# A change to a kernel

A Trainium2 kernel in raw Bass. Each change is traced through the code before it is run; then its result is given, and at the end why.

## The inputs

From the reference program:

~~~python
kernel_name = 'mk_early_fusion_d1_tok_img1024_r4_b2ac00'
~~~

The reference program's inputs, by name, type and shape:

~~~text
x: float32 [8, 256, 64, 2]
txt: float32 [8, 128, 256]
L0_tok_log_dt: float32 [256]
L0_tok_inv_A_real: float32 [256, 64]
L0_tok_A_imag: float32 [256, 64]
L0_tok_B_ri: float32 [256, 64, 2]
L0_attn_W_k: float32 [256, 256]
L0_attn_W_v: float32 [256, 256]
L0_attn_W_q: float32 [256, 256]
L0_ffn_router_w: float32 [8, 256]
L0_ffn_experts_bias: float32 [8]
L0_ffn_w1: float32 [8, 256, 512]
L0_ffn_w3: float32 [8, 256, 512]
L0_ffn_w2: float32 [8, 512, 256]
L0_ffn_sw1: float32 [1, 256, 512]
L0_ffn_sw3: float32 [1, 256, 512]
L0_ffn_sw2: float32 [1, 512, 256]
~~~

## The kernel

This version passes the check below. Parts that the changes do not touch are left out, as marked.

~~~python
from contextlib import ExitStack
import concourse.bass as bass
from concourse import mybir
from concourse.alu_op_type import AluOpType as ALU
F32 = mybir.dt.float32
I32 = mybir.dt.int32
ACT = mybir.ActivationFunctionType
AX_X = mybir.AxisListType.X
P = 128
LN_EPS = 1e-5
NORM_EPS = 1e-6
def early_fusion_kernel(nc, x, txt, log_dt, inv_A_real, A_imag, B_ri, W_k, W_v, W_q,
                        router_w, experts_bias, w1, w3, w2, sw1, sw3, sw2, out):
    T, H, N, _ = x.shape
    TXT = txt.shape[1]
    D = txt.shape[2]
    HH = H // P
    BT = (H + TXT) // P
    G = T * BT
    BLK = 8
    NB = D // BLK
    E, HID = router_w.shape[0], w1.shape[2]
    KF = D // P
# ... lines 24 to 26 left out
    CA = T * AP_
    NS = 2 * G + E - 1
    CG = G // 2
    CH = 16
    NCH = P // CH
    with ExitStack() as ctx:
        def sb(name, shape, dt=F32, c=ctx):
            return c.enter_context(nc.sbuf_tensor(name, shape, dt))
        def ps(name, shape, c=ctx):
            return c.enter_context(nc.psum_tensor(name, shape, F32))
        def sem(name):
            return ctx.enter_context(nc.semaphore(name))
        X = sb("X", [P, G, D])
        ident = sb("ident", [P, P])
        wT = sb("wT", [P, KF, 3 * D])
        rwT = sb("rwT", [P, KF, E])
# ... lines 43 to 48 stand in the diff
        logits = sb("logits", [P, G, E])
        tri = sb("tri", [P, P])
        ones = sb("ones", [P, P])
        iota = sb("iota", [P, P])
        row1 = sb("row1", [P, G])
        pad1 = sb("pad1", [P, 1])
        steps = sb("steps", [P, G])
        rk = sb("rk", [P, E])
# ... lines 57 to 76 left out
        Z = sb("Z", [P, BQ, P], c=ssm)
        ssm.close()
        scan = ExitStack()
        KVQ = sb("KVQ", [P, G, 3, D], c=scan)
        S = sb("S", [P, BT, NB, BLK, BLK], c=scan)
        tmp = sb("tmp", [P, BT, NB, BLK, BLK], c=scan)
        tq = sb("tq", [P, NB, BLK, BLK], c=scan)
        xn1 = sb("xn1", [P, BT, D], c=scan)
# ... lines 85 to 89 left out
        rn = sb("rn", [P, NN + BT], c=scan)
        dl = sb("dl", [P, D], c=scan)
        Sq = sb("Sq", [P, BT, D], c=scan)
        sl = sb("sl", [P, BT, D], c=scan)
        st2 = sb("st2", [P, 6], c=scan)
        xs = sb("xs", [P, BT, D], c=scan)
        ag = sb("ag", [P, 2], c=scan)
        mean2 = sb("mean2", [P, BT], c=scan)
        xn2 = sb("xn2", [P, BT, D], c=scan)
        xT2 = sb("xT2", [P, KF, P], c=scan)
# ... lines 100 to 104 left out
        WE = sb("WE", [P, E * EW])
# ... lines 106 to 109 left out
        route_mem = ExitStack()
        wt = sb("wt", [P, 2, G], c=route_mem)
        den2 = sb("den2", [P, G], c=route_mem)
        top = sb("top", [P, 2, G], c=route_mem)
        M = sb("M", [P, 2, G, E], c=route_mem)
        Mc = sb("Mc", [P, G, E], c=route_mem)
        va = sb("va", [P, G, E], c=route_mem)
        rb = sb("rb", [P, G], c=route_mem)
        cnt = sb("cnt", [P, 2, G, E], c=route_mem)
        pos = sb("pos", [P, G, E], c=route_mem)
        over = sb("over", [P, E, G], c=route_mem)
        ends = sb("ends", [P, 3, E], c=route_mem)
        sp_ = sb("slot_pos", [P, 2, G, E], c=route_mem)
# ... lines 123 to 129 stand in the diff
        e_f = sb("e_f", [1, NS], c=route_mem)
        route_mem.close()
        xg = sb("xg", [P, 2, D])
        gcol = [sb(f"gcol{r}", [P, 1], I32) for r in range(2)]
        scol = [sb(f"scol{r}", [P, 1], I32) for r in range(2)]
        xTe = sb("xTe", [P, 2, KF, P])
        sge = sb("sge", [P, 2, HID])
        ae = sb("ae", [P, 2, HID])
        aTe = sb("aTe", [P, 2, KH, P])
        ysc = sb("ysc", [P, 2, D])
        xn2_rows = nc.dram_tensor("xn2_rows", (G * P, D), F32).ap()
# ... lines 141 to 150 left out
        tp = ps("tp", [P, 2, D])
        pR = ps("pR", [P, 512])
        pkv = ps("pkv", [P, 2 * D])
        pq = ps("pq", [P, 512])
        pg = ps("pg", [P, HID])
        pu = ps("pu", [P, HID])
        pa = ps("pa", [P, KH, P])
# ... lines 158 to 169 stand in the diff
        block = ctx.enter_context(nc.Block())
        xv = X[:, :, :].rearrange("p (c q) (a b) -> p c q a b", q=BT, b=BQ)
        AHEAD, LAST_LAG = 2 * BT, 8
        def run_experts(eng, step):
            for n in range(4):
                step(n, n % 2)
            with eng.Fori(2, NS // 2 - 1) as h:
                for r in range(2):
                    step(2 * h + r, r, h)
            for n in range(NS // 2 * 2 - 2, NS + 1):
# ... lines 180 to 190 left out
        def _(sp):
# ... lines 192 to 200 left out
            sp.dma_start(xv_txt(X, BT), txt.rearrange("t p d -> p t d")).then_inc(s["ld_txt"], 16)
            sp.dma_start(sW13[:, 0], sw1[0].rearrange("(k p) n -> p k n", p=P)).then_inc(s["ld_sh"], 16)
            sp.dma_start(sW13[:, 1], sw3[0].rearrange("(k p) n -> p k n", p=P)).then_inc(s["ld_sh"], 16)
            sp.dma_start(sW2[:], sw2[0].rearrange("(k p) n -> p k n", p=P)).then_inc(s["ld_sh"], 16)
            def load_expert(e):
                for k, w in enumerate((w1, w3, w2)):
                    sp.dma_start(WE[:, e * EW + k * KF * HID:e * EW + (k + 1) * KF * HID].rearrange(
                        "p (k n) -> p k n", n=w.shape[2]), w[e].rearrange("(k p) n -> p k n", p=P)
                        ).then_inc(s["ld_we"], 16)
            def step(g, has, bt=None, t=None):
                b = g % BT if bt is None else bt
                if has(5):
                    i = g - 5
                    sp.wait_ge(s["xn2_ready"], i + 1)
                    rows = xn2_rows.rearrange("(g p) d -> p g d", p=P)[:, ix(i), :]
                    sp.dma_start(rows, xn2[:, (b - 5) % BT][:, None, :]).then_inc(s[f"xn2_st{(b - 5) % BT}"], 16)
# ... lines 217 to 229 left out
        def _(pool):
# ... lines 231 to 236 left out
            pool.affine_select(out=tri[:], in_=ones[:], compare_op=ALU.is_gt, fill=0.0, base=0,
                               pattern=[[1, P]], channel_multiplier=-1).then_inc(s["tables_ready"], 1)
            for table, pattern, base, per_row in ((iota, [[1, P]], 0, 0), (row1, [[P, G]], 1, 1),
                                                  (pad1, [[0, 1]], G * P + 1, 1), (steps, [[P, G]], 0, 0),
                                                  (rk, [[-1, E]], E, 0)):
                pool.iota(table[:], pattern=pattern, base=base, channel_multiplier=per_row,
                          allow_small_or_imprecise_dtypes=True).then_inc(s["tables_ready"], 1)
            n = 0
            for k, (A, top) in enumerate(doublings(Q, Pw, BQ, AP_)):
                m, w = top
                pool.wait_ge(s["q_pool_in"], k + 1)
                o = qt[:, 3, :, 0:w]
                pool.tensor_tensor(o, A[:, 1, :, 1:1 + w], A[:, 0, :, m:m + 1].to_broadcast([P, P, w]),
                                   ALU.mult).then_inc(s["pool_ssm"], 1)
                n += 1
                pool.wait_ge(s["pool_ssm"], n)
                pool.wait_ge(s["q_dve"], k + 1)
# ... lines 254 to 257 left out
            for j in range(NCH):
# ... lines 259 to 262 left out
                if j == 0:
                    pool.wait_ge(s["pool_ssm"], n)
                    pool.wait_ge(s["q_pool_in"], n // 2 + 1)
                pool.tensor_tensor(w4, d, pp, ALU.mult).then_inc(s["pool_ssm"], 1)
                n += 1
                pool.wait_ge(s["pool_ssm"], n)
                pool.wait_ge(s["w_in"], j + 1)
                if j >= 2:
                    pool.wait_ge(s["ssm_sum"], j - 1)
                pool.tensor_tensor(Wc[:, j % 2, 1], Wt[:, j % 2, 2], Wt[:, j % 2, 3], ALU.add
                                   ).then_inc(s["wi_ready"], 1)
            def step(g, has, bt=None, t=None):
                b = g % BT if bt is None else bt
                if has(-2):
                    kn(g + 2, (b + 2) % BT, (g + 2) // BT if t is None else t + (1 if b else 0))
                if has(0):
                    pool.wait_ge(s["tanh_done"], g + 1)
                    if gt(g, 0):
                        pool.wait_ge(s["sq_ready"], g)
                    q = KVQ[:, ix(g), 2].rearrange("p a (n j) -> p (a n) j", j=BLK)
                    pool.tensor_tensor(tq[:], S[:, b], q[:, :, None, :].to_broadcast([P, NB, BLK, BLK]),
                                       ALU.mult).then_inc(s["o_ready"], 1)
                if has(1):
# ... lines 286 to 291 stand in the diff
                k = KVQ[:, ix(i), 0].rearrange("p a (n j) -> p (a n) j", j=BLK)
                pool.tensor_tensor(k, k, rn[:, b * NB:(b + 1) * NB, None].to_broadcast([P, NB, BLK]), ALU.mult
                                   ).then_inc(s["kn_ready"], 1)
# ... lines 295 to 300 stand in the diff
                    pool.wait_ge(s["te_done"], n - 1)
                pool.sem_inc(s["gather_turn"], 1)
                pool.indirect_dma_start(out=xg[:, r], out_offset=None, in_=xn2_rows,
                                        in_offset=bass.IndirectOffsetOnAxis(ap=gcol[r][:], axis=0)
                                        ).then_inc(s[f"gathered{r}"], 16)
            for i in range(BT):
                pool.wait_ge(s[f"xn2_st{i}"], 16 * (G // BT))
            gather(0, 0, 0)
            gather(1, 1, 0)
            def expert(n, r, h=None):
                if not isinstance(n, int) or n + 2 < NS:
                    gather(n + 2, r, h)
                if 1 <= n <= NS if isinstance(n, int) else True:
# ... lines 314 to 320 left out
                    pool.indirect_dma_start(
                        out=row_sums, out_offset=bass.IndirectOffsetOnAxis(ap=scol[1 - r][:], axis=0),
                        in_=ysc[:, 1 - r], in_offset=None, compute_op=ALU.add).then_inc(s["scattered"], 16)
            run_experts(pool, expert)
        @block.scalar
        def _(act):
# ... lines 327 to 340 left out
            act.activation(wT[:].rearrange("p k (w o) -> p k w o", w=3), pW[:, :, :].rearrange(
                "p w (k o) -> p k w o", k=KF), ACT.Copy).then_inc(s["wt_copied"], 1)
            act.wait_ge(s["tr_done"], 1)
            act.activation(rwT[:], pA[:, 0, 0:KF * E].rearrange("p (k e) -> p k e", k=KF), ACT.Copy
                           ).then_inc(s["rwt_copied"], 1)
            for j in range(NCH):
                act.wait_ge(s["ssm_sum"], j + 1)
                act.activation(Z[:, :, j * CH:(j + 1) * CH].rearrange("p b h -> p h b"), pZ[:, j % 2], ACT.Copy
                               ).then_inc(s["z_copied"], 1)
            for j in range(BQ // 4):
                act.wait_ge(s["zt_done"], j + 1)
# ... lines 352 to 357 stand in the diff
                    act.wait_ge(s["proj_done"], i)
                act.activation(xT1[:], tp[:, 0].rearrange("p (k n) -> p k n", k=KF), ACT.Copy
                               ).then_inc(s["xt1_ready"], 1)
            def front2(i):
                act.wait_ge(s["proj_done"], i + 1)
                kvq = KVQ[:, ix(i)].rearrange("p a w d -> p (a w) d")
                act.activation(kvq[:, 0:2], pkv[:].rearrange("p (w d) -> p w d", w=2), ACT.Copy
                               ).then_inc(s["kvq_ready"], 1)
                act.activation(kvq[:, 2], pq[:, 0:D], ACT.Copy).then_inc(s["kvq_ready"], 1)
                if gt(i, 0):
                    act.wait_ge(s["n2_ready"], i)
                act.activation(ksq[:].rearrange("p n j -> p (n j)"), pkv[:, 0:D], ACT.Square
                               ).then_inc(s["ksq_ready"], 1)
            def root(n):
                act.wait_ge(s["n2_ready"], min(n * BT + BT, G) if isinstance(n, int) else n * BT + BT)
# ... lines 373 to 379 stand in the diff
                    act.wait_ge(s["nv_one"], 1)
                    root(0)
# ... lines 382 to 394 stand in the diff
                    root((g // BT if t is None else t) + 1)
                if has(3):
# ... lines 397 to 417 stand in the diff
                if has(1):
                    c = (b - 1) % BT
                    act.wait_ge(s["sq_ready"], g)
                    if gt(g, BT):
                        act.wait_ge(s["x2_ready"], g - BT)
                    act.activation(sl[:, c], Sq[:, c], ACT.Silu).then_inc(s["sl_ready"], 1)
            run(act, step)
            act.wait_ge(s["masks_ready"], 2)
            act.activation(wt[:, 1], den2[:], ACT.Exp).then_inc(s["exp2_done"], 1)
# ... lines 427 to 433 left out
            def expert(n, r, h=None):
                if not isinstance(n, int) or n < NS:
# ... lines 436 to 438 left out
                    act.activation(sge[:, r], pg[:], ACT.Silu).then_inc(s["sge_ready"], 1)
                if 1 <= n <= NS if isinstance(n, int) else True:
# ... lines 441 to 443 left out
                    act.activation(aTe[:, 1 - r], pa[:], ACT.Copy).then_inc(s["ate_ready"], 1)
# ... lines 445 to 448 left out
        def _(dve):
# ... lines 450 to 474 left out
            for k, (A, (m, w)) in enumerate(levels):
                if k == 0:
                    dve.wait_ge(s["q_pool_in"], 1)
# ... lines 478 to 480 left out
                if k > 0:
                    dve.wait_ge(s["pool_ssm"], 2 * k)
                    if A is not levels[k - 1][0]:
                        link(dve.tensor_copy(Pw[:, 0, :, 1], Q[:, 0, :, BQ]))
                        dve.tensor_scalar(Pw[:, 1, :, 1], Q[:, 1, :, BQ], -1.0, None, ALU.mult
                                          ).then_inc(s["q_pool_in"], 1)
                        dve.wait_ge(s["q_pool_in"], k + 1)
                dve.tensor_tensor(qt[:, 2, :, 0:w], ar, bi, ALU.mult).then_inc(s["q_dve"], 1)
# ... lines 489 to 494 left out
                if k + 1 < len(levels) and levels[k + 1][0] is A:
                    dve.wait_ge(s["pool_ssm"], 2 * k + 2)
                    dve.engine_nop().then_inc(s["q_pool_in"], 1)
                if k == 0:
                    pass
            dve.engine_nop().then_inc(s["q_pool_in"], 1)
# ... lines 501 to 503 left out
            for o, (re, im) in enumerate(((0, 1), (1, 2))):
# ... lines 505 to 507 left out
                dve.tensor_tensor(Dc[:, o], Dc[:, o], Dt[:, o], ALU.add).then_inc(s["dc_ready"], 1)
# ... lines 509 to 511 left out
            for j in range(NCH):
                sl_ = slice(j * CH, (j + 1) * CH)
                d = [Dc[:, r, sl_, :, None].to_broadcast([P, CH, T, AP_]) for r in range(2)]
                pp = [Pw[:, r, sl_, None, :].to_broadcast([P, CH, T, AP_]) for r in range(2)]
                w4 = [Wt[:, j % 2, i].rearrange("p h (c a) -> p h c a", a=AP_) for i in range(4)]
                if j >= 2:
                    dve.wait_ge(s["wi_ready"], j - 1)
                dve.tensor_tensor(w4[2], d[0], pp[1], ALU.mult).then_inc(s["w_in"], 1)
                link(dve.tensor_tensor(w4[0], d[0], pp[0], ALU.mult))
                link(dve.tensor_tensor(w4[1], d[1], pp[1], ALU.mult))
                if j >= 2:
# ... lines 523 to 550 stand in the diff
            def roots(n):
                dve.wait_ge(s["root_ready"], n + 1)
                dve.tensor_scalar(sd[:, 0:NN], sd[:, 0:NN], NORM_EPS, None, ALU.add).then_inc(s["eps_added"], 1)
                dve.wait_ge(s["eps_added"], n + 1)
                dve.reciprocal(rn[:], sd[:]).then_inc(s["rn_ready"], 1)
            dve.memset(nv[:], 1.0).then_inc(s["nv_one"], 1)
# ... lines 557 to 578 stand in the diff
                if has(3):
                    dve.wait_ge(s["st2_done"], g - 2)
# ... lines 581 to 592 stand in the diff
                    if gt(i, 0):
                        dve.wait_ge(s["at_done"], i)
                    dve.tensor_tensor(aa[:], sg[:], pu[:], ALU.mult).then_inc(s["m_done"], 1)
                if has(3):
                    c = (b - 3) % BT
                    dve.wait_ge(s["mv2_ready"], g - 2)
# ... lines 599 to 608 stand in the diff
                                      ALU.add).then_inc(s["logit_ready"], 1)
                if has(8):
                    i = g - 8
# ... lines 612 to 619 stand in the diff
                    if b == 1:
                        dve.wait_ge(s["root_ready"], ti + 2)
# ... lines 622 to 632 stand in the diff
                    if gt(g, BT):
# ... lines 634 to 647 stand in the diff
                    if b == 1:
                        dve.wait_ge(s["rn_ready"], ti + 2)
                    if gt(i, BT - 1):
                        dve.wait_ge(s["t2_done"], i - BT + 1)
                        dve.wait_ge(s[f"xn2_st{c}"], 16 * (ti - 2 + (1 if b == 2 else 0)))
                    dve.wait_ge(s["xs_copied"], i + 1)
                    dve.tensor_scalar(xn2[:, c], X[:, ix(i)].rearrange("p a d -> p (a d)"), mean2[:, c:c + 1],
                                      rn[:, NN + c:NN + c + 1], ALU.subtract, ALU.mult
                                      ).then_inc(s["xn2_ready"], 1)
                if has(2):
                    dve.wait_ge(s["x2_ready"], g - 1)
                    if has(3):
                        dve.wait_ge(s["mv2_ready"], g - 2)
                    dve.bn_stats(st2[:], xs[:, (b - 2) % BT]).then_inc(s["st2_done"], 1)
            run(dve, step)
            dve.wait_ge(s["tables_ready"], 7)
            dve.wait_ge(s["logit_ready"], G)
            full = [P, G, E]
            links = [0]
            def then(ins):
                links[0] += 1
                ins.then_inc(s["route"], 1)
                dve.wait_ge(s["route"], links[0])
# ... lines 671 to 681 left out
            dve.tensor_tensor(Mc[:], M[:, 0], M[:, 1], ALU.add).then_inc(s["masks_ready"], 1)
            dve.tensor_tensor(den2[:], top[:, 1], top[:, 0], ALU.subtract).then_inc(s["masks_ready"], 1)
            tot = pu[:, 0:G * E].rearrange("p (g e) -> p g e", e=E)
            before = pg[:, 0:G * E].rearrange("p (g e) -> p g e", e=E)
            dve.wait_ge(s["counts_done"], 1)
            then(dve.tensor_copy(cnt[:, 0], tot))
            c, d = 0, 1
            while d < G:
                dve.tensor_copy(cnt[:, 1 - c, 0:d], cnt[:, c, 0:d])
                then(dve.tensor_tensor(cnt[:, 1 - c, d:], cnt[:, c, d:], cnt[:, c, 0:G - d], ALU.add))
                c, d = 1 - c, 2 * d
            dve.tensor_tensor(pos[:], cnt[:, c], tot, ALU.subtract).then_inc(s["route"], 1)
            links[0] += 1
            then(dve.tensor_tensor(over[:], cnt[:, c, G - 1, :, None].to_broadcast([P, E, G]),
                                   steps[:, None, :].to_broadcast([P, E, G]), ALU.is_gt))
            then(dve.tensor_reduce(ends[:, 2], over[:], AX_X, ALU.add))
            then(dve.tensor_copy(ends[:, 0], ends[:, 2]))
            c, d = 0, 1
            while d < E:
# ... lines 701 to 706 stand in the diff
            then(dve.tensor_tensor(pos[:], pos[:], before, ALU.add))
            then(dve.tensor_tensor(sp_[:], M[:], pos[:, None, :, :].to_broadcast([P, 2, G, E]), ALU.mult))
            then(dve.tensor_reduce(slot[:], sp_[:], AX_X, ALU.add))
# ... lines 710 to 716 stand in the diff
            then(dve.tensor_tensor(wt[:, 1], wt[:, 1], wt[:, 0], ALU.mult))
            for i in range(BT):
# ... lines 719 to 735 stand in the diff
            pa_ = pa[:].rearrange("p k n -> p (k n)")
            dve.wait_ge(s["slots_done"], 1)
            dve.tensor_copy(wslot[:], pa_[:, NS:2 * NS]).then_inc(s["tabs_ready"], 1)
            dve.tensor_scalar(gidx[:], pa_[:, 0:NS], -1.0, 0.0, ALU.add, ALU.max).then_inc(s["tabs_ready"], 1)
            then(dve.tensor_scalar(sidx[:], pa_[:, 0:NS], 0.0, pad1[:], ALU.is_equal, ALU.mult))
            then(dve.tensor_tensor(sidx[:], sidx[:], pa_[:, 0:NS], ALU.add))
            dve.tensor_scalar(sidx[:], sidx[:], -1.0, None, ALU.add).then_inc(s["tabs_ready"], 1)
            dve.wait_ge(s["tabs_ready"], 4)
            for r in range(2):
                dve.tensor_copy(gcol[r][:], gidx[:, r:r + 1]).then_inc(s["gcol_ready"], 1)
            def expert(n, r, h=None):
                if not isinstance(n, int) or n + 2 < NS:
                    dve.wait_ge(s[f"gathered{r}"], 16 * (n // 2 + 1 if isinstance(n, int) else h + 1))
                    dve.wait_ge(s["tabs_ready"], 4)
                    dve.tensor_copy(gcol[r][:], gidx[:, ix(n + 2)]).then_inc(s["gcol_ready"], 1)
                if 1 <= n <= NS if isinstance(n, int) else True:
                    if gt(n, 2):
                        dve.wait_ge(s["scattered"], 16 * (n - 2))
                    dve.wait_ge(s["tabs_ready"], 4)
                    dve.tensor_copy(scol[1 - r][:], sidx[:, ix(n - 1)]).then_inc(s["scol_ready"], 1)
                if not isinstance(n, int) or n < NS:
# ... lines 757 to 760 left out
                    dve.tensor_tensor(ae[:, r], sge[:, r], pu[:], ALU.mult).then_inc(s["ae_ready"], 1)
# ... lines 762 to 767 left out
        def _(pe):
# ... lines 769 to 772 left out
            for i, src in enumerate((inA[:], inI[:], bv[:, 0], bv[:, 1])):
                mm = pe.transpose(pA[:, i], src, ident[:])
            mm.then_inc(s["ta_done"], 1)
            for c in range(T):
# ... lines 777 to 779 left out
                for r in range(2):
                    i = 2 * c + r
                    mm = pe.transpose(pC[:, i // 4, i % 4], cv[:, r], ident[:])
            mm.then_inc(s["tc_done"], 1)
            pe.wait_ge(s["ld_w"], 48)
            for w in range(3):
                for k in range(KF):
                    for o in range(KF):
                        mm = pe.transpose(pW[:, w, k * D + o * P:k * D + (o + 1) * P],
# ... lines 789 to 791 left out
            pe.wait_ge(s["q_pool_in"], 1)
            pe.wait_ge(s["b2_done"], 3)
            for k in range(KF):
                mm = pe.transpose(pA[:, 0, k * E:(k + 1) * E], rraw[:, k * P:(k + 1) * P], ident[0:E, 0:E])
            mm.then_inc(s["tr_done"], 1)
# ... lines 797 to 799 left out
            for j in range(NCH):
                pe.wait_ge(s["wr_ready"], j + 1)
                pe.wait_ge(s["wi_ready"], j + 1)
                if j >= 2:
                    pe.wait_ge(s["z_copied"], j - 1)
                for h in range(CH):
                    for q in range(HH):
                        r0 = q * N
                        for r in range(2):
                            mm = pe.matmul(pZ[r0:r0 + CA, j % 2, h], Wc[r0:r0 + N, j % 2, r, h],
                                           Q[r0:r0 + N, r, j * CH + h, 0:BQ], start=(r == 0), stop=(r == 1))
                mm.then_inc(s["ssm_sum"], 1)
            pe.wait_ge(s["z_copied"], NCH)
            for j in range(BQ // 4):
                if j >= 2:
                    pe.wait_ge(s["xd_copied"], j - 1)
                for b in range(4):
                    mm = pe.transpose(pX[:, j % 2, b], Z[:, 4 * j + b], ident[:])
                mm.then_inc(s["zt_done"], 1)
            pe.wait_ge(s["xd_copied"], BQ // 4)
            def turn1(i, b):
                pe.wait_ge(s["xn1_ready"], i + 1)
                if gt(i, 0):
                    pe.wait_ge(s["xt1_ready"], i)
                for k in range(KF):
                    mm = pe.transpose(tp[:, 0, k * P:(k + 1) * P], xn1[:, b, k * P:(k + 1) * P], ident[:])
                mm.then_inc(s["t1_done"], 1)
            def project(i):
                pe.wait_ge(s["xt1_ready"], i + 1)
                if gt(i, 0):
                    pe.wait_ge(s["kvq_ready"], 2 * i)
                    pe.wait_ge(s["ksq_ready"], i)
                for k in range(KF):
                    pe.matmul(pkv[:], xT1[:, k], wT[:, k, 0:2 * D], start=(k == 0), stop=(k == KF - 1))
                    mm = pe.matmul(pq[:, 0:D], xT1[:, k], wT[:, k, 2 * D:3 * D], start=(k == 0), stop=(k == KF - 1))
                mm.then_inc(s["proj_done"], 1)
            for i in range(AHEAD):
                turn1(i, i % BT)
# ... lines 838 to 855 stand in the diff
                    if gt(i, 0):
                        pe.wait_ge(s["at_ready"], i)
# ... lines 858 to 895 stand in the diff
            pe.matmul(pg[:, 0:G * E], tri[:], m, start=True, stop=True)
# ... lines 897 to 903 stand in the diff
            pe.wait_ge(s["ld_we"], 16 * 3 * E)
            pe.wait_ge(s["tabs_ready"], 4)
            def turn(n, r, h):
                pe.wait_ge(s[f"gathered{r}"], 16 * (n // 2 + 1 if isinstance(n, int) else h + 1))
                if gt(n, 1):
                    pe.wait_ge(s["xte_ready"], n - 1)
                for k in range(KF):
                    mm = pe.transpose((pkv, pq)[r][:, k * P:(k + 1) * P], xg[:, r, k * P:(k + 1) * P], ident[:])
                mm.then_inc(s["te_done"], 1)
# ... lines 913 to 915 left out
            def expert(n, r, h=None):
                now = not isinstance(n, int) or n < NS
                last = 1 <= n <= NS if isinstance(n, int) else True
                if now:
# ... lines 920 to 923 left out
                    for k in range(KF):
                        mm = pe.matmul(pg[:], xTe[:, r, k], WE[:, bass.ds(w + k * HID, HID)],
                                       start=(k == 0), stop=(k == KF - 1))
                    mm.then_inc(s["g_done"], 1)
                if last:
# ... lines 929 to 931 left out
                    for k in range(KH):
                        mm = pe.transpose(pa[:, k], ae[:, 1 - r, k * P:(k + 1) * P], ident[:])
                    mm.then_inc(s["ate_done"], 1)
                if not isinstance(n, int) or n + 1 < NS:
                    turn(n + 1, 1 - r, None if h is None else h + r)
                if now:
                    for k in range(KF):
                        mm = pe.matmul(pu[:], xTe[:, r, k], WE[:, bass.ds(w + (KF + k) * HID, HID)],
                                       start=(k == 0), stop=(k == KF - 1))
                    mm.then_inc(s["u_done"], 1)
                if last:
# ... lines 943 to 946 left out
                    for k in range(KH):
                        mm = pe.matmul((py, pR)[r][:, 0:D], aTe[:, 1 - r, k], WE[:, bass.ds(w + 2 * KF * HID + k * D, D)],
                                       start=(k == 0), stop=(k == KH - 1))
                    mm.then_inc(s["ye_done"], 1)
            run_experts(pe, expert)
def ix(i):
    return bass.ds(i, 1)
def gt(i, n):
    return not isinstance(i, int) or i > n
# ... lines 956 to 989 left out
~~~

## The check

Each version is built for the chip and then run in the instruction-level simulator with its race detector on. The run must end, and the outputs must be finite and agree with the reference within bounds. A version can fail by a data race, a semaphore race, a deadlock, NaN or inf, wrong values, a read of memory that it has not written, or a refusal by the build. The simulator fills memory that was never written with NaN and refuses most reads of bytes that still belong to an earlier tile. The race detector takes semaphore waits and drains, with what follows from them, as order. Queue order serves between TensorE's matmuls and transposes, except in the row-tile case below; on another engine it does not order a compute instruction's write after an earlier compute instruction's read, whatever the distance. It also counts as data races, when nothing orders them, two engines on one PSUM bank and 32-partition quadrant, reads included; two matmuls from different row tiles of one tiling mode into one bank and quadrant; and two Pool instructions in which different Q7 cores both read or both write the same 16 partitions, the cores being counted from each operand's start partition. A wait on an engine's compute instruction covers its earlier compute instructions. Most reads of SBUF or PSUM bytes last written under another tensor's name are refused, padding included.

## Change 1, to the kernel above

~~~diff
--- before.py
+++ after.py
@@ -43,6 +43,7 @@
         biasb = sb("biasb", [P, E])
         mv1 = sb("mv1", [P, G, 2])
         rstd1 = sb("rstd1", [P, G])
+        shift1 = sb("shift1", [P, G])
         st1 = sb("st1", [P, G, 6])
         sW13 = sb("sW13", [P, 2, KF, HID])
         sW2 = sb("sW2", [P, KH, D])
@@ -123,7 +124,7 @@
         slot = sb("slot", [P, 2, G], c=route_mem)
         sloti = sb("sloti", [P, 3, 2, G], I32, c=route_mem)
         slotf = sb("slotf", [P, 2, 2, G], c=route_mem)
-        eq = sb("eq", [P, CG, NS], c=route_mem)
+        eq = sb("eq", [P, 2, CG, NS], c=route_mem)
         A1 = sb("A1", [P, 2 * G, P], c=route_mem)
         B1 = sb("B1", [P, 2 * G, 2, NS], c=route_mem)
         e_lt = sb("e_lt", [1, NS, E], c=route_mem)
@@ -158,12 +159,12 @@
         py = ps("py", [P, 512])
         names = """ld_a ld_c0 ld_c1 ld_b ld_w ld_r ld_txt ld_sh ld_dt ld_bias id0 ident_ready consts
             ta_done tc_done tw_done tr_done exp_done b2_done wt_copied rwt_copied dve_ssm pool_ssm dc_ready
-            q_pool_in q_dve w_in wr_ready wi_ready ssm_sum z_copied zt_done xa_copied xd_copied st1_done var1 sd1 rstd1_done s_zero
+            q_pool_in q_dve w_in wr_ready wi_ready ssm_sum z_copied zt_done xa_copied xd_copied st1_done var1 sd1 rstd1_done
             xn1_ready t1_done xt1_ready proj_done kvq_ready ksq_ready n2_ready root_ready eps_added rn_ready kn_ready xs_copied nv_one var2_ready mean2_ready
             a1_done a2_done a3_done outer_ready u_ready tanh_done o_ready sq_ready sl_ready h1_ready x2_ready
-            st2_done mv2_ready xn2_ready t2_done xt2_ready gu_done sg_ready m_done a_ready
+            st2_done mv2_ready xn2_ready t2_done xt2_ready logit_done gs_done gu_done sg_ready m_done a_ready
             at_done at_ready y_done y_added logit_ready stored
-            xn2_st0 xn2_st1 xn2_st2 ld_we rk_ready tables_ready route masks_ready counts_done exp2_done onehot_ready slots_done tabs_ready
+            xn2_st0 xn2_st1 xn2_st2 ld_we rk_ready tables_ready route masks_ready counts_done exp2_done slots_ready onehot_ready place_ready slots_done tabs_ready
             sums_set gather_turn scatter_turn gcol_ready scol_ready gathered0 gathered1 ysc_ready scattered te_done xte_ready g_done sge_ready
             u_done ae_ready ate_done ate_ready ye_done""".split()
         s = {n: sem(n) for n in names}
@@ -286,6 +287,12 @@
                     c = (b - 1) % BT
                     pool.wait_ge(s["sl_ready"], g)
                     pool.tensor_tensor(sl[:, c], sl[:, c], Sq[:, c], ALU.mult).then_inc(s["h1_ready"], 1)
+                    pool.wait_ge(s["h1_ready"], g)
+                    if gt(g, BT):
+                        pool.wait_ge(s["xs_copied"], g - BT)
+                        pool.wait_ge(s["st2_done"], g - BT)
+                    pool.tensor_tensor(xs[:, c], X[:, ix(g - 1)].rearrange("p a d -> p (a d)"), sl[:, c], ALU.add
+                                       ).then_inc(s["x2_ready"], 1)
             def kn(i, b, ti):
                 if b == 0:
                     pool.wait_ge(s["rn_ready"], ti + 1)
@@ -295,6 +302,12 @@
             kn(0, 0, 0)
             kn(1, 1, 0)
             run(pool, step)
+            for j in range(0, 2 * G, CG):
+                k, g, c = j // G, j % G, j // CG
+                pool.wait_ge(s["onehot_ready"], c + 1)
+                for w, by in enumerate((row1[:, g:g + CG, None], wt[:, k, g:g + CG, None])):
+                    pool.tensor_tensor(B1[:, j:j + CG, w], eq[:, c % 2], by.to_broadcast([P, CG, NS]), ALU.mult
+                                       ).then_inc(s["place_ready"], 1)
             def gather(n, r, h):
                 pool.wait_ge(s["gcol_ready"], n + 1)
                 if gt(n, 1):
@@ -352,6 +365,12 @@
                 act.activation(x_slot(xv, 0, j), pX[:, j % 2, :, 0], ACT.Copy).then_inc(s["xa_copied"], 1)
             act.wait_ge(s["var1"], 1)
             act.activation(rstd1[:], rstd1[:], ACT.Sqrt).then_inc(s["sd1"], 1)
+            act.wait_ge(s["rstd1_done"], 2)
+            def rows(i, b):
+                if gt(i, BT - 1):
+                    act.wait_ge(s["t1_done"], i - BT + 1)
+                act.activation(xn1[:, b], X[:, ix(i)].rearrange("p a d -> p (a d)"), ACT.Identity,
+                               scale=rstd1[:, ix(i)], bias=shift1[:, ix(i)]).then_inc(s["xn1_ready"], 1)
             def front(i):
                 act.wait_ge(s["t1_done"], i + 1)
                 if gt(i, 0):
@@ -373,7 +392,10 @@
                 if gt(n, 0):
                     act.wait_ge(s["rn_ready"], n)
                 act.activation(sd[:], nv[:], ACT.Sqrt).then_inc(s["root_ready"], 1)
+            rows(0, 0)
             for i in range(AHEAD):
+                if i + 1 < AHEAD:
+                    rows(i + 1, (i + 1) % BT)
                 front(i)
                 front2(i)
                 if i == BT - 1:
@@ -382,13 +404,22 @@
             def step(g, has, bt=None, t=None):
                 b = g % BT if bt is None else bt
                 if has(-AHEAD):
-                    front(g + AHEAD)
+                    rows(g + AHEAD, b)
                 if has(7):
                     i = g - 7
-                    act.wait_ge(s["gu_done"], i + 1)
+                    act.wait_ge(s["gs_done"], i + 1)
                     if gt(i, 0):
                         act.wait_ge(s["m_done"], i)
                     act.activation(sg[:], pg[:], ACT.Silu).then_inc(s["sg_ready"], 1)
+                if has(6):
+                    i = g - 6
+                    act.wait_ge(s["t2_done"], i + 1)
+                    if gt(i, 0):
+                        act.wait_ge(s["gu_done"], i)
+                    act.activation(xT2[:], tp[:, 1].rearrange("p (k n) -> p k n", k=KF), ACT.Copy
+                                   ).then_inc(s["xt2_ready"], 1)
+                if has(-AHEAD):
+                    front(g + AHEAD)
                 if b == 1 and any(map(has, (-2, 3, 4, 5))):
                     if has(3):
                         act.wait_ge(s["var2_ready"], g - 2)
@@ -397,21 +428,14 @@
                     act.wait_ge(s["x2_ready"], g - 2)
                     act.activation(X[:, ix(g - 3)].rearrange("p a d -> p (a d)"), xs[:, (b - 3) % BT], ACT.Copy
                                    ).then_inc(s["xs_copied"], 1)
-                if has(-AHEAD):
-                    front2(g + AHEAD)
                 if has(7):
                     i = g - 7
                     act.wait_ge(s["at_done"], i + 1)
                     if gt(i, 0):
                         act.wait_ge(s["y_done"], i)
                     act.activation(aT[:], pa[:], ACT.Copy).then_inc(s["at_ready"], 1)
-                if has(6):
-                    i = g - 6
-                    act.wait_ge(s["t2_done"], i + 1)
-                    if gt(i, 0):
-                        act.wait_ge(s["gu_done"], i)
-                    act.activation(xT2[:], tp[:, 1].rearrange("p (k n) -> p k n", k=KF), ACT.Copy
-                                   ).then_inc(s["xt2_ready"], 1)
+                if has(-AHEAD):
+                    front2(g + AHEAD)
                 if has(0):
                     act.wait_ge(s["u_ready"], g + 1)
                     act.activation(S[:, b], S[:, b], ACT.Tanh).then_inc(s["tanh_done"], 1)
@@ -523,28 +547,26 @@
                     dve.wait_ge(s["ssm_sum"], j - 1)
                 dve.tensor_tensor(Wc[:, j % 2, 0], Wt[:, j % 2, 0], Wt[:, j % 2, 1], ALU.subtract
                                   ).then_inc(s["wr_ready"], 1)
+            dve.wait_ge(s["ld_txt"], 16)
+            for g in range(BT - 1, G, BT):
+                dve.bn_stats(st1[:, g], X[:, g]).then_inc(s["st1_done"], 1)
             for j in range(BQ // 4):
                 dve.wait_ge(s["xa_copied"], j + 1)
                 dve.tensor_copy(x_slot(xv, 1, j), pX[:, j % 2, :, 1]).then_inc(s["xd_copied"], 1)
             dve.wait_ge(s["xd_copied"], BQ // 4)
-            dve.wait_ge(s["ld_txt"], 16)
             for g in range(G):
-                dve.bn_stats(st1[:, g], X[:, g]).then_inc(s["st1_done"], 1)
+                if g % BT < BT - 1:
+                    dve.bn_stats(st1[:, g], X[:, g]).then_inc(s["st1_done"], 1)
+            dve.wait_ge(s["st1_done"], G)
             for g in range(G):
-                dve.wait_ge(s["st1_done"], g + 1)
                 dve.bn_aggr(mv1[:, g], st1[:, g]).then_inc(s["st1_done"], 1)
             dve.wait_ge(s["st1_done"], 2 * G)
             dve.tensor_scalar(rstd1[:], mv1[:, :, 1], LN_EPS, None, ALU.add).then_inc(s["var1"], 1)
             dve.wait_ge(s["sd1"], 1)
             dve.reciprocal(rstd1[:], rstd1[:]).then_inc(s["rstd1_done"], 1)
-            dve.memset(S[:], 0.0).then_inc(s["s_zero"], 1)
             dve.wait_ge(s["rstd1_done"], 1)
-            dve.wait_ge(s["s_zero"], 1)
-            def front(i, b):
-                if gt(i, BT - 1):
-                    dve.wait_ge(s["t1_done"], i - BT + 1)
-                dve.tensor_scalar(xn1[:, b], X[:, ix(i)].rearrange("p a d -> p (a d)"), mv1[:, ix(i), 0:1].rearrange("p a b -> p (a b)"),
-                                  rstd1[:, ix(i)], ALU.subtract, ALU.mult).then_inc(s["xn1_ready"], 1)
+            dve.scalar_tensor_tensor(out=shift1[:], in0=mv1[:, :, 0], scalar=-1.0, in1=rstd1[:], op0=ALU.mult,
+                                     op1=ALU.mult).then_inc(s["rstd1_done"], 1)
             def norm(i, b):
                 dve.wait_ge(s["ksq_ready"], i + 1)
                 dve.tensor_reduce(nv[:, b * NB:(b + 1) * NB], ksq[:], AX_X, ALU.add).then_inc(s["n2_ready"], 1)
@@ -557,22 +579,16 @@
             dve.wait_ge(s["nv_one"], 1)
             dve.wait_ge(s["ld_bias"], 16)
             for i in range(BT):
-                front(i, i)
-            for i in range(BT):
                 norm(i, i)
-            for i in range(BT, AHEAD):
-                front(i, i % BT)
             roots(0)
             for i in range(BT, AHEAD - 1):
                 norm(i, i % BT)
             def read(i, b):
                 k = KVQ[:, ix(i), 0].rearrange("p a (n j) -> p (a n) j", j=BLK)
                 dve.wait_ge(s["kn_ready"], i + 1)
-                if gt(i, BT - 1):
-                    dve.wait_ge(s["tanh_done"], i - 2)
+                dve.wait_ge(s["tanh_done"], i - BT + 1)
                 dve.tensor_tensor(tmp[:, b], S[:, b], k[:, :, None, :].to_broadcast([P, NB, BLK, BLK]), ALU.mult
                                   ).then_inc(s["a1_done"], 1)
-            read(0, 0)
             def step(g, has, bt=None, t=None):
                 b = g % BT if bt is None else bt
                 ti = g // BT if t is None else t
@@ -581,12 +597,10 @@
                     if gt(g, 3):
                         dve.wait_ge(s["mean2_ready"], g - 3)
                         dve.wait_ge(s["var2_ready"], g - 3)
-                if has(-AHEAD):
-                    front(g + AHEAD, b)
+                if has(-1) and gt(g, BT - 2):
+                    read(g + 1, (b + 1) % BT)
                 if has(3):
                     dve.bn_aggr(ag[:], st2[:]).then_inc(s["mv2_ready"], 1)
-                if has(-1):
-                    read(g + 1, (b + 1) % BT)
                 if has(7):
                     i = g - 7
                     dve.wait_ge(s["sg_ready"], i + 1)
@@ -599,10 +613,10 @@
                     dve.tensor_copy(mean2[:, c:c + 1], ag[:, 0:1]).then_inc(s["mean2_ready"], 1)
                     dve.tensor_scalar(nv[:, NN + c:NN + c + 1], ag[:, 1:2], LN_EPS, None, ALU.add
                                       ).then_inc(s["var2_ready"], 1)
-                if has(0):
+                if has(0) and gt(g, BT - 1):
                     kvq = KVQ[:, ix(g)].rearrange("p a w d -> p (a w) d")
                     k = kvq[:, 0].rearrange("p (n j) -> p n j", j=BLK)[:, :, None, :].to_broadcast([P, NB, BLK, BLK])
-                    dve.wait_ge(s["a2_done"], g + 1)
+                    dve.wait_ge(s["a2_done"], g - BT + 1)
                     dve.tensor_tensor(dl[:], kvq[:, 1], pR[:, 0:D], ALU.subtract).then_inc(s["a3_done"], 1)
                 if has(7):
                     dve.tensor_tensor(logits[:, ix(g - 7)].rearrange("p a e -> p (a e)"), py[:, D:D + E], biasb[:],
@@ -612,8 +626,8 @@
                     xr = X[:, ix(i)].rearrange("p a d -> p (a d)")
                     dve.wait_ge(s["y_done"], i + 1)
                     dve.tensor_tensor(xr, xr, py[:, 0:D], ALU.add).then_inc(s["y_added"], 1)
-                if has(0):
-                    dve.wait_ge(s["a3_done"], g + 1)
+                if has(0) and gt(g, BT - 1):
+                    dve.wait_ge(s["a3_done"], g - BT + 1)
                     dve.tensor_tensor(tmp[:, b], dl[:].rearrange("p (n i) -> p n i", i=BLK)[:, :, :, None]
                                       .to_broadcast([P, NB, BLK, BLK]), k, ALU.mult).then_inc(s["outer_ready"], 1)
                 if has(-5):
@@ -622,11 +636,16 @@
                     norm(g + 5, (b + 5) % BT)
                 if b == 1 and any(map(has, (-2, 3, 4, 5))):
                     roots(ti + 1)
-                if has(0):
-                    dve.wait_ge(s["outer_ready"], g + 1)
-                    if gt(g, BT - 1):
-                        dve.wait_ge(s["o_ready"], g - 2)
+                if has(0) and gt(g, BT - 1):
+                    dve.wait_ge(s["outer_ready"], g - BT + 1)
+                    dve.wait_ge(s["o_ready"], g - 2)
                     dve.tensor_tensor(S[:, b], S[:, b], tmp[:, b], ALU.add).then_inc(s["u_ready"], 1)
+                elif has(0):
+                    kvq = KVQ[:, g]
+                    k = kvq[:, 0].rearrange("p (n j) -> p n j", j=BLK)[:, :, None, :].to_broadcast([P, NB, BLK, BLK])
+                    dve.wait_ge(s["kn_ready"], g + 1)
+                    dve.tensor_tensor(S[:, b], kvq[:, 1].rearrange("p (n i) -> p n i", i=BLK)[:, :, :, None]
+                                      .to_broadcast([P, NB, BLK, BLK]), k, ALU.mult).then_inc(s["u_ready"], 1)
                 if has(1):
                     c = (b - 1) % BT
                     dve.wait_ge(s["o_ready"], g)
@@ -634,14 +653,6 @@
                         dve.wait_ge(s["h1_ready"], g - BT)
                     dve.tensor_reduce(Sq[:, c].rearrange("p (n i) -> p n i", i=BLK), tq[:], AX_X, ALU.add
                                       ).then_inc(s["sq_ready"], 1)
-                if has(2):
-                    i = g - 2
-                    c = (b - 2) % BT
-                    xr = X[:, ix(i)].rearrange("p a d -> p (a d)")
-                    dve.wait_ge(s["h1_ready"], i + 1)
-                    if gt(i, BT - 1):
-                        dve.wait_ge(s["xs_copied"], i - BT + 1)
-                    dve.tensor_tensor(xs[:, c], xr, sl[:, c], ALU.add).then_inc(s["x2_ready"], 1)
                 if has(5):
                     i = g - 5
                     c = (b - 5) % BT
@@ -701,6 +712,7 @@
                 dve.tensor_copy(ends[:, 1 - c, 0:d], ends[:, c, 0:d])
                 then(dve.tensor_tensor(ends[:, 1 - c, d:], ends[:, c, d:], ends[:, c, 0:E - d], ALU.add))
                 c, d = 1 - c, 2 * d
+            ce = c
             then(dve.tensor_tensor(ends[:, 2], ends[:, c], ends[:, 2], ALU.subtract))
             then(dve.scalar_tensor_tensor(out=pos[:], in0=ends[:, 2, None, :].to_broadcast(full), scalar=float(P),
                                           in1=pos[:], op0=ALU.mult, op1=ALU.add))
@@ -710,7 +722,8 @@
             then(dve.tensor_copy(sloti[:, 0], slot[:]))
             dve.tensor_scalar(sloti[:, 1], sloti[:, 0], P.bit_length() - 1, None, ALU.arith_shift_right)
             then(dve.tensor_scalar(sloti[:, 2], sloti[:, 0], P - 1, None, ALU.bitwise_and))
-            then(dve.tensor_copy(slotf[:], sloti[:, 1:3]))
+            dve.tensor_copy(slotf[:], sloti[:, 1:3]).then_inc(s["slots_ready"], 1)
+            dve.wait_ge(s["slots_ready"], 1)
             dve.wait_ge(s["exp2_done"], 1)
             then(dve.tensor_scalar(den2[:], wt[:, 1], 1.0, None, ALU.add))
             then(dve.reciprocal(wt[:, 0], den2[:]))
@@ -719,17 +732,16 @@
                 dve.wait_ge(s[f"xn2_st{i}"], 16 * (G // BT))
             for j in range(0, 2 * G, CG):
                 k, g = j // G, j % G
-                if j:
-                    dve.wait_ge(s["onehot_ready"], j // CG)
-                then(dve.tensor_tensor(eq[:], slotf[:, 0, k, g:g + CG, None].to_broadcast([P, CG, NS]),
-                                       iota[:, None, 0:NS].to_broadcast([P, CG, NS]), ALU.is_equal))
+                c = j // CG
+                if c >= 2:
+                    dve.wait_ge(s["place_ready"], 2 * c - 2)
+                dve.tensor_tensor(eq[:, c % 2], slotf[:, 0, k, g:g + CG, None].to_broadcast([P, CG, NS]),
+                                  iota[:, None, 0:NS].to_broadcast([P, CG, NS]), ALU.is_equal
+                                  ).then_inc(s["onehot_ready"], 1)
                 dve.tensor_tensor(A1[:, j:j + CG], slotf[:, 1, k, g:g + CG, None].to_broadcast([P, CG, P]),
-                                  iota[:, None, :].to_broadcast([P, CG, P]), ALU.is_equal)
-                dve.tensor_tensor(B1[:, j:j + CG, 0], eq[:], row1[:, g:g + CG, None].to_broadcast(
-                    [P, CG, NS]), ALU.mult)
-                dve.tensor_tensor(B1[:, j:j + CG, 1], eq[:], wt[:, k, g:g + CG, None].to_broadcast(
-                    [P, CG, NS]), ALU.mult).then_inc(s["onehot_ready"], 1)
-            then(dve.tensor_tensor(e_lt[:], ends[0:1, c, None, :].to_broadcast([1, NS, E]),
+                                  iota[:, None, :].to_broadcast([P, CG, P]), ALU.is_equal
+                                  ).then_inc(s["slots_ready"], 1)
+            then(dve.tensor_tensor(e_lt[:], ends[0:1, ce, None, :].to_broadcast([1, NS, E]),
                                    iota[0:1, 0:NS, None].to_broadcast([1, NS, E]), ALU.is_le))
             then(dve.tensor_reduce(e_f[:], e_lt[:], AX_X, ALU.add))
             dve.tensor_scalar(etab[:], e_f[:], float(E - 1), None, ALU.min).then_inc(s["tabs_ready"], 1)
@@ -838,18 +850,39 @@
                 project(i)
             pe.wait_ge(s["ld_sh"], 48)
             def read_sum(i, b):
-                pe.wait_ge(s["a1_done"], i + 1)
-                if gt(i, 0):
-                    pe.wait_ge(s["a3_done"], i)
+                pe.wait_ge(s["a1_done"], i - BT + 1)
+                if gt(i, BT):
+                    pe.wait_ge(s["a3_done"], i - BT)
                 for jj in range(BLK):
                     mm = pe.matmul(pR[:, 0:D], ident[:], tmp[:, b, :, :, jj], start=(jj == 0), stop=(jj == BLK - 1))
                 mm.then_inc(s["a2_done"], 1)
-            read_sum(0, 0)
             def step(g, has, bt=None, t=None):
                 b = g % BT if bt is None else bt
+                i = g - 6
+                if has(6):
+                    pe.wait_ge(s["xn2_ready"], i + 1)
+                    if gt(i, 0):
+                        pe.wait_ge(s["xt2_ready"], i)
+                    for k in range(KF):
+                        mm = pe.transpose(tp[:, 1, k * P:(k + 1) * P], xn2[:, b, k * P:(k + 1) * P], ident[:])
+                    mm.then_inc(s["t2_done"], 1)
                 if has(-AHEAD):
                     turn1(g + AHEAD, b)
-                    project(g + AHEAD)
+                if has(6):
+                    pe.wait_ge(s["xt2_ready"], i + 1)
+                    if gt(i, 0):
+                        pe.wait_ge(s["logit_ready"], i)
+                        pe.wait_ge(s["sg_ready"], i)
+                    if has(8):
+                        pe.wait_ge(s["y_added"], i - 1)
+                    for k in range(KF):
+                        mm = pe.matmul(py[:, D:D + E], xT2[:, k], rwT[:, k], start=(k == 0), stop=(k == KF - 1))
+                    mm.then_inc(s["logit_done"], 1)
+                    for k in range(KF):
+                        mm = pe.matmul(pg[:], xT2[:, k], sW13[:, 0, k], start=(k == 0), stop=(k == KF - 1))
+                    mm.then_inc(s["gs_done"], 1)
+                if has(-1) and gt(g, BT - 2):
+                    read_sum(g + 1, (b + 1) % BT)
                 if has(7):
                     i = g - 7
                     pe.wait_ge(s["m_done"], i + 1)
@@ -858,38 +891,21 @@
                     for k in range(KH):
                         mm = pe.transpose(pa[:, k], aa[:, k * P:(k + 1) * P], ident[:])
                     mm.then_inc(s["at_done"], 1)
-                if has(-1):
-                    read_sum(g + 1, (b + 1) % BT)
+                if has(-AHEAD):
+                    project(g + AHEAD)
                 if has(6):
-                    i = g - 6
-                    pe.wait_ge(s["xn2_ready"], i + 1)
-                    if gt(i, 0):
-                        pe.wait_ge(s["xt2_ready"], i)
                     for k in range(KF):
-                        mm = pe.transpose(tp[:, 1, k * P:(k + 1) * P], xn2[:, b, k * P:(k + 1) * P], ident[:])
-                    mm.then_inc(s["t2_done"], 1)
+                        mm = pe.matmul(pu[:], xT2[:, k], sW13[:, 1, k], start=(k == 0), stop=(k == KF - 1))
+                    mm.then_inc(s["gu_done"], 1)
                 if has(7):
                     i = g - 7
                     pe.wait_ge(s["at_ready"], i + 1)
                     if gt(i, 0):
                         pe.wait_ge(s["y_added"], i)
-                        pe.wait_ge(s["logit_ready"], i + 1)
+                    pe.wait_ge(s["logit_ready"], i + 1)
                     for k in range(KH):
                         mm = pe.matmul(py[:, 0:D], aT[:, k], sW2[:, k], start=(k == 0), stop=(k == KH - 1))
                     mm.then_inc(s["y_done"], 1)
-                if has(6):
-                    i = g - 6
-                    pe.wait_ge(s["xt2_ready"], i + 1)
-                    if gt(i, 0):
-                        pe.wait_ge(s["logit_ready"], i)
-                    if has(8):
-                        pe.wait_ge(s["y_added"], i - 1)
-                    for k in range(KF):
-                        pe.matmul(py[:, D:D + E], xT2[:, k], rwT[:, k], start=(k == 0), stop=(k == KF - 1))
-                    for w, dst in ((0, pg), (1, pu)):
-                        for k in range(KF):
-                            mm = pe.matmul(dst[:], xT2[:, k], sW13[:, w, k], start=(k == 0), stop=(k == KF - 1))
-                    mm.then_inc(s["gu_done"], 1)
             run(pe, step)
             pe.wait_ge(s["masks_ready"], 1)
             m = Mc[:].rearrange("p g e -> p (g e)")
@@ -897,7 +913,8 @@
             pe.matmul(pu[:, 0:G * E], ones[:], m, start=True, stop=True).then_inc(s["counts_done"], 1)
             for j in range(2 * G):
                 if j % CG == 0:
-                    pe.wait_ge(s["onehot_ready"], j // CG + 1)
+                    pe.wait_ge(s["slots_ready"], j // CG + 2)
+                    pe.wait_ge(s["place_ready"], 2 * (j // CG) + 2)
                 mm = pe.matmul(pa[:].rearrange("p k n -> p (k n)")[:, 0:2 * NS], A1[:, j],
                                B1[:, j].rearrange("p w n -> p (w n)"), start=(j == 0), stop=(j == 2 * G - 1))
             mm.then_inc(s["slots_done"], 1)
~~~

### Trace

1. Hunks in order.
 - Allocation: new `shift1` [P,G]; `eq` gains a leading 2.
 - Names: `s_zero` goes; `logit_done`, `gs_done`, `slots_ready` and `place_ready` come.
 - Pool: takes over the `xs` add (`x2_ready`) and the two `B1` products (`place_ready`).
 - Scalar: takes over `xn1` through `rows`; the `sg` Silu waits on `gs_done`; the `xT2` copy moves before `front`; `front2` moves later.
 - Vector: `st1` order, `shift1`, no memset of `S`, and a direct first write of `S` for g < BT with shifted `a1/a2/a3/outer` counts.
 - Routing: `ce`, `slots_ready`, and a two-slot `eq`.
 - TensorE: `read_sum` counts shift. In `step` the order becomes t2, turn1, logits, pg, read_sum, aa transposes, project, pu, y. The tail waits on `slots_ready` and `place_ready`.

2. Space and names. `xn2_st0` to `xn2_st2` give BT = 3, so AHEAD = 6. `shift1` adds 4G bytes and `eq` adds 4·CG·NS. The total cannot be formed because parts are left out, and the growth is small. Net three semaphores are added to a list of about a hundred, and the Trainium skill's overview gives 256 per core.

3. Does `shift1` hold the right value? `rows` computes `X*rstd1 + shift1` with shift1 = −mean·rstd, which equals (X − mean)·rstd. The vector engine increments `rstd1_done` to 1 at the reciprocal and waits for it, then to 2 at `shift1`. Scalar waits for 2 before the first `rows`. The last writes of `X` precede `st1`, which is chained through `st1_done`. Closed.

4. Is `S` written before it is read, now that the memset is gone? For g = 0, 1, 2 the `elif has(0)` branch writes all of `S[:, b]` from v and k after `kn_ready >= g+1`, and increments `u_ready`. Tanh waits for `u_ready >= g+1`. For g = 3, `read(3, 0)` is issued in step 2 and waits `tanh_done >= 1`, which is token 0 in slot 0. `a1_done` then counts 1, `read_sum(3)` waits for 1, and `dl` waits `a2_done >= 1`. The counts agree.

5. Pool `xs`. At g, `x2_ready` is incremented after `h1_ready >= g`. With g > 3 it waits `xs_copied` and `st2_done` at g − 3, the token g − 4 that last held the slot. The first waits pass at g = 1. Scalar's `x2_ready >= g-2` and the vector's `>= g-1` count the same events. No gap.

6. Routing. There are four chunks, c = 0..3. Vector increments `onehot_ready` after each `eq`; Pool waits c+1 and adds two to `place_ready`. Rewriting slot c%2 at c = 2 needs `place_ready >= 2`, which is both products of chunk 0; at c = 3 it needs 4. `slots_ready` is 1 after `slotf`, and each `A1` adds one. PE waits c+2 for chunk c, then `place_ready >= 2c+2`; the last chunk needs 5 and 8, and both totals are reached. `ce` keeps the scan index that the loop variable `c` would overwrite. Closed.

7. PE and scalar ordering: can they lock? In step g PE needs `xt2_ready` g−5, which scalar gives in its own step g after `t2_done`. Then `pg` needs `sg_ready >= g-6`, token g−7, which scalar issues earlier in step g. Project needs `xt1_ready` g+7, issued by scalar's `front` right after `xT2`. `front2` waits `proj_done`, and `aT` before it waits `at_done`, which PE reaches before project. No cycle shows.

8. Is `pu` complete when the vector engine multiplies it? The lines are `dve.wait_ge(s["sg_ready"], i + 1)`, `at_done` for i > 0, then `tensor_tensor(aa[:], sg[:], pu[:], ...)`. Before the change `sg_ready` followed `gu_done`, incremented after the last `pu` matmul. Now it follows `gs_done`, incremented after the `pg` matmuls. `pu` for the same token comes later in PE's step, after read_sum, the aa transposes and project.
 First trip, i = 0: PE step 6 issues pg, increments `gs_done` to 1, runs read_sum(7), project(12) where present, then pu and `gu_done` = 1. Scalar step 7 waits `gs_done >= 1`, runs Silu and sets `sg_ready` = 1. Vector step 7 waits `sg_ready >= 1` and reads `pu`.

9. Could another wait stand in for `gu_done`? Scalar's earlier `front2(12)` gives at most `proj_done` 13, which precedes pu. Scalar's `gu_done` wait in step 7 (`>= 1`, for `xT2`) comes after the Silu that raised `sg_ready`. Vector's `y_done` wait for token 0 is in `has(8)`, in step 8. `read(8)` in step 7 waits `kn_ready` and `tanh_done`, which rest on projections and earlier scalar work. `m_done` points the other way. Nothing printed orders the `pu` matmul before the read. A middle trip, i = 5, has the same shape. The last token has fewer neighbours and also only `gs_done`. Hence a write by TensorE and a read by the vector engine on bank `pu` are unordered. The Trainium skill on PSUM also says two engines on one bank and quadrant collide.

10. The bank of `tp`. `pkv` [P, 2D] is a single matmul output, so 2D ≤ 512 and `tp` [P, 2, D] fits one 2 KiB bank. In step g PE finishes t2 into `tp[:, 1]` and goes on to `turn1`, writing `tp[:, 0]` after `xn1_ready` g+7 and `xt1_ready` g+6. Scalar gives both before its `xT2` copy. The copy of `tp[:, 1]` starts after `t2_done`, so it is unordered with the turn1 writes in the same bank. In the old order the `xt2_ready` wait sat between t2 and the next turn1. This holds wherever `has(6)` and `has(-AHEAD)` meet.

11. The logits are still covered: `py[:, D:D+E]` is issued before pg, so `gs_done` covers it, and y waits `logit_ready >= i+1`. `pu` reuse is covered by PE's `m_done >= i+1` wait in `has(7)` ahead of the pu matmuls.

12. Ranking. The missing `pu` order is present for every token on every schedule, and the `tp` bank overlap is of the same kind. In practice pu may land in time, so wrong values are less likely to be what is reported. Counts close elsewhere, so neither hang nor build refusal is expected. The forecast is a data race found by the detector, in PSUM between TensorE and the vector or scalar engine.

Verdict before the run: it fails with a data race (chance of passing: 4 in 100).

### Result

The version failed with a data race.

~~~text
RaceCondition: Single-core race (core 0)
WRITE(rn) without proper synchronization with prior op READ(rn) which is Pool instruction #48, but this WRITE is only synchronized with Pool instructions through #47.
Prior Instruction I-268 :  PL TensorTensor out=[dt.float32@KVQ_set+768:[[18432, 128], [1, 256]]] in=[dt.float32@KVQ_set+768:[[18432, 128], [1, 256]], dt.float32@rn_set+32:[[99, 128], [1, 32], [0, 8]]] op=AluOpType.mult  update:S[kn_ready]++1
Current Instruction I-1742 : DVE Reciprocal wait:S[eps_added]>=2 out=[dt.float32@rn_set:[[99, 128], [1, 99]]] in=[dt.float32@sd_set:[[99, 128], [1, 99]]]  update:S[rn_ready]++1
~~~

## Trying a fix

The prior op is `kn(1, 1, 0)`, Pool #48, reading `rn` from element 32; the current `reciprocal`, waiting `eps_added >= 2`, is `roots(1)` in vector step 1 and rewrites all 99 columns. Formerly `read(2)` waited `kn_ready >= 3` first. The new `gt(g, BT - 2)` skips it, so step 0's `kn_ready >= 1` covers only #47. `roots` must follow its three `kn` reads: wait for `g + 2` there, under `has(-1)` so the tail asks no more than G. Lost order recurs thrice. Steps 8 and 10 name `pu` without `gu_done` and bank `tp` shared by the `xT2` copy and `turn1`. Also, `y` for token g - 8 now follows the logits matmul for g - 7, so reading those logits races on bank `py`; it needs `y_done >= g - 7`.

~~~diff
--- before.py
+++ after.py
@@ -605,4 +605,5 @@
                     i = g - 7
                     dve.wait_ge(s["sg_ready"], i + 1)
+                    dve.wait_ge(s["gu_done"], i + 1)
                     if gt(i, 0):
                         dve.wait_ge(s["at_done"], i)
@@ -620,4 +621,6 @@
                     dve.tensor_tensor(dl[:], kvq[:, 1], pR[:, 0:D], ALU.subtract).then_inc(s["a3_done"], 1)
                 if has(7):
+                    if has(8):
+                        dve.wait_ge(s["y_done"], g - 7)
                     dve.tensor_tensor(logits[:, ix(g - 7)].rearrange("p a e -> p (a e)"), py[:, D:D + E], biasb[:],
                                       ALU.add).then_inc(s["logit_ready"], 1)
@@ -636,4 +639,6 @@
                     norm(g + 5, (b + 5) % BT)
                 if b == 1 and any(map(has, (-2, 3, 4, 5))):
+                    if has(-1):
+                        dve.wait_ge(s["kn_ready"], g + 2)
                     roots(ti + 1)
                 if has(0) and gt(g, BT - 1):
@@ -867,8 +872,8 @@
                         mm = pe.transpose(tp[:, 1, k * P:(k + 1) * P], xn2[:, b, k * P:(k + 1) * P], ident[:])
                     mm.then_inc(s["t2_done"], 1)
+                    pe.wait_ge(s["xt2_ready"], i + 1)
                 if has(-AHEAD):
                     turn1(g + AHEAD, b)
                 if has(6):
-                    pe.wait_ge(s["xt2_ready"], i + 1)
                     if gt(i, 0):
                         pe.wait_ge(s["logit_ready"], i)
~~~

Before `roots(1)` the count 3 covers `kn` for tokens 0 to 2, all needing only `rn_ready >= 1`. The `gu_done` and `y_done` waits ask for work of TensorE step g - 1, which needs vector steps up to g - 1. The moved `xt2_ready` wait needs nothing from `turn1` of its step. No cycle or space is added. A further unordered pair in the reordered loops or in left-out lines remains the main risk. Chance of passing: 77 in 100.

The patched version passed the check.

The run confirms that the four hunks together satisfy the check; no hunk was tested alone, and the patched version was not run on a chip. The patch cures the `rn` fault by restoring the lost `kn_ready` order. It gives up the overlap of `turn1(g + AHEAD, b)` with the `xT2` copy. The `kn_ready` wait could also stand inside `roots`, for n above 0, if its count never exceeds G.

## Why change 1 failed

The deciding rule, from the check's text and the message, is that a write must be ordered after another engine's earlier read of the same bytes. Before the change, `read(2)` ran ahead of `roots(1)` and its wait covered all three `kn` reads. From step 4 on, `read(5)` waits for 6, so only `roots(1)` is exposed. A run on a chip could come out wrong: the Trainium skill's architecture page calls unsynchronised access to one memory a real hazard. No chip run is shown.

The trace in hindsight. The outcome was reached by a wrong cause: steps 8 and 12 blamed `pu`. Step 4 came closest, quoting `kn_ready >= g+1`, but never set that wait against `roots`, which runs before it in step 1.

Step 12 is false: "a data race found by the detector, in PSUM". The message names `rn`, in SBUF, between Pool and the vector engine.

Step 11 is false: "The logits are still covered". The logits matmul is, but `y` of token i − 1 follows logits i on TensorE, and its wait on the logits reads is only `logit_ready` i. It can meet the vector engine's read of logits i in bank `py`; the patched version adds a `y_done` wait.

Steps 8 and 10 stand from the code, though no run shows them; the patched version closes them with `gu_done` and by putting `turn1` behind `xt2_ready`.

To carry over. When a change skips or moves an instruction on any trip, list the waits that go with it, and check each later access on that engine, such as the write of `rn` in `roots(1)`, that relied on them.
